# A change to a kernel

A Trainium2 kernel in Tile for eight cores. Each change is traced through the code before it is run; then its result is given, and at the end why.

## The inputs

From the reference program:

~~~python
kernel_name = 'mk_adaln_d1_jaxref_r4_e2a5cf'
~~~

The reference program's inputs, by name, type and shape, before any split over the cores:

~~~text
L0_attn_hidden_states: bfloat16 [4, 1024, 256]
L0_attn_Wq: bfloat16 [1024, 256]
L0_attn_Wk: bfloat16 [1024, 256]
L0_attn_Wv: bfloat16 [1024, 256]
L0_attn_Wa: bfloat16 [16, 256]
L0_attn_ba: bfloat16 [16]
L0_attn_Wb: bfloat16 [16, 256]
L0_attn_bb: bfloat16 [16]
L0_attn_conv_q_w: bfloat16 [1024, 1, 4]
L0_attn_conv_q_b: bfloat16 [1024]
L0_attn_conv_k_w: bfloat16 [1024, 1, 4]
L0_attn_conv_k_b: bfloat16 [1024]
L0_attn_conv_v_w: bfloat16 [1024, 1, 4]
L0_attn_conv_v_b: bfloat16 [1024]
L0_attn_Wg: bfloat16 [1024, 256]
L0_attn_bg: bfloat16 [1024]
L0_attn_Wo: bfloat16 [256, 1024]
L0_ffn_router_w: bfloat16 [8, 256]
L0_ffn_w1: bfloat16 [8, 512, 256]
L0_ffn_b1: bfloat16 [8, 512]
L0_ffn_w2: bfloat16 [8, 256, 512]
L0_ffn_b2: bfloat16 [8, 256]
L0_c: bfloat16 [4, 256]
L0_wmod: bfloat16 [256, 1536]
~~~

## The kernel

This version passes the check below. Lines that stand in the diff are not repeated here, as marked.

~~~python
from concourse import mybir
import concourse.bass as bass
from concourse.kernels.custom_comms import collective
BF = mybir.dt.bfloat16
F32 = mybir.dt.float32
I32 = mybir.dt.int32
ACT = mybir.ActivationFunctionType
ALU = mybir.AluOpType
AX = mybir.AxisListType
def input_shard_spec():
    ab = ("core_a", "core_b")
    return {
        "L0_attn_hidden_states": (ab, None, None),
        "L0_attn_Wq": ("hbm", None),
        "L0_attn_Wk": ("hbm", None),
        "L0_attn_Wv": ("hbm", None),
        "L0_attn_Wg": ("hbm", None),
        "L0_attn_Wa": ("hbm", None),
        "L0_attn_Wb": ("hbm", None),
        "L0_attn_ba": ("hbm",),
        "L0_attn_bb": ("hbm",),
        "L0_attn_conv_q_w": ("hbm", None, None),
        "L0_attn_conv_k_w": ("hbm", None, None),
        "L0_attn_conv_v_w": ("hbm", None, None),
        "L0_attn_conv_q_b": ("hbm",),
        "L0_attn_conv_k_b": ("hbm",),
        "L0_attn_conv_v_b": ("hbm",),
        "L0_attn_bg": ("hbm",),
# ... lines 29 to 36 stand in the diff
    pid = nc.partition_id()
    x_in = ins["L0_attn_hidden_states"]
    NC_, NP, CH = 16, 4, 64
    U = NC_ * NP
    import contextlib
    es = contextlib.ExitStack()
    cst = es.enter_context(tc.sbuf_pool(name="cst", bufs=1))
    big = es.enter_context(tc.sbuf_pool(name="big", bufs=1))
    wk = es.enter_context(tc.sbuf_pool(name="wk", bufs=2))
    ps = es.enter_context(tc.psum_pool(name="ps", bufs=8))
    def psum(shape, dt=F32, name="pt"):
        t = ps.tile([128, 512], F32, name="pt", tag="pt")
        n = 1
        for s in shape[1:]:
            n *= s
        v = t[:] if dt == F32 else t[:].bitcast(dt)
        v = v[:, 0:n]
        if len(shape) == 3:
            v = v.rearrange("p (a b) -> p a b", a=shape[1])
        elif len(shape) == 4:
            v = v.rearrange("p (a b c) -> p a b c", a=shape[1], b=shape[2])
        return v
    def q3(n):
        return ins[f"L0_attn_{n}"].rearrange("(a p) -> a p", p=128)
    xt = big.tile([128, 8, 256], BF, name="xt", tag="xt")
    nc.sync.dma_start(out=xt[:, 0:4], in_=x_in[0, 0:512].rearrange("(a p) d -> p a d", p=128))
    nc.sync.dma_start(out=xt[:, 4:8], in_=x_in[0, 512:1024].rearrange("(a p) d -> p a d", p=128))
    crow = cst.tile([2, 128], BF, name="crow")
    nc.scalar.dma_start(out=crow[:], in_=ins["L0_c"][0].rearrange("(a p) -> a p", p=128))
    wab = cst.tile([16, 256], BF, name="wab")
    nc.scalar.dma_start(out=wab[0:8, :], in_=ins["L0_attn_Wa"][:, :])
    nc.scalar.dma_start(out=wab[8:16, :], in_=ins["L0_attn_Wb"][:, :])
    wmod = big.tile([128, 2, 1536], BF, name="wmod", tag="sA")
    nc.sync.dma_start(out=wmod[:], in_=ins["L0_wmod"].rearrange("(a p) n -> p a n", p=128))
    cw = {}
    for n in "kqv":
        cw[n] = cst.tile([128, 4, 4], BF, name=f"cw{n}")
        nc.scalar.dma_start(out=cw[n][:], in_=ins[f"L0_attn_conv_{n}_w"].rearrange("(a p) o k -> p a (o k)", p=128))
    abb = cst.tile([1, 16], BF, name="abb")
    nc.scalar.dma_start(out=abb[:, 0:8], in_=ins["L0_attn_ba"].rearrange("(o a) -> o a", o=1))
    nc.scalar.dma_start(out=abb[:, 8:16], in_=ins["L0_attn_bb"].rearrange("(o a) -> o a", o=1))
    brow = cst.tile([16, 128], BF, name="brow")
    for i, n in enumerate(["conv_q_b", "conv_k_b", "conv_v_b", "bg"]):
        nc.scalar.dma_start(out=brow[4 * i:4 * i + 4, :], in_=q3(n))
    WT_ = {}
    for n in "kqvg":
        WT_[n] = big.tile([128, 2, 512], BF, name=f"W{n}T", tag=f"W{n}T")
        nc.sync.dma_start_transpose(out=WT_[n][:], in_=ins[f"L0_attn_W{n}"][:, :])
    rwn = cst.tile([8, 256], BF, name="rwn")
    nc.sync.dma_start(out=rwn[:], in_=ins["L0_ffn_router_w"][:, :])
    b1n = cst.tile([32, 128], BF, name="b1n")
    nc.sync.dma_start(out=b1n[:], in_=ins["L0_ffn_b1"].rearrange("e (a p) -> (e a) p", p=128))
    b2n = cst.tile([8, 256], BF, name="b2n")
    nc.sync.dma_start(out=b2n[:], in_=ins["L0_ffn_b2"][:, :])
    hfi = pid % 2
    xo = []
    for h in range(2):
        xo.append(big.tile([128, 2, 256], BF, name=f"xo{h}"))
        nc.sync.dma_start(out=xo[h][:], in_=x_in[0, bass.ds(hfi * 256 + h * 512, 256), :].rearrange("(a p) d -> p a d", p=128))
# ... lines 96 to 105 stand in the diff
                    pattern=[[-1, 128]], channel_multiplier=1)
    identf = cst.tile([128, 128], F32, name="identf")
    V.tensor_copy(identf[:], ident[:])
    id2 = cst.tile([128, 64], BF, name="id2")
    V.tensor_tensor(id2[:], ident[:, 0:64], ident[:, 64:128], op=ALU.add)
    ones = cst.tile([128, 64], BF, name="ones")
    V.memset(ones[:], 1.0)
    zer = cst.tile([128, 64], F32, name="zer")
    V.memset(zer[:], 0.0)
    epsc = cst.tile([128, 1], F32, name="epsc")
    V.memset(epsc[:], 1e-5)
    stmp = cst.tile([128, 32], BF, name="stmp")
    G.memset(stmp[:], 1.0)
    G.affine_select(out=stmp[:], in_=stmp[:], compare_op=ALU.is_ge, fill=0.0, base=0,
                    pattern=[[-4, 32]], channel_multiplier=1)
    G.affine_select(out=stmp[:], in_=stmp[:], compare_op=ALU.is_ge, fill=0.0, base=3,
                    pattern=[[4, 32]], channel_multiplier=-1)
    selc = cst.tile([128, 16], BF, name="selc")
    V.tensor_tensor(selc[:], stmp[:, 0:16], stmp[:, 16:32], op=ALU.add)
    dm = cst.tile([128, 4], F32, name="dm")
    V.tensor_reduce(dm[:], identf[:].rearrange("p (k a) -> p a k", a=4), axis=AX.X, op=ALU.add)
    e63 = cst.tile([128, 2, 64], F32, name="e63")
    V.tensor_copy(e63[:, 0], identf[:, 63:64].to_broadcast([128, 64]))
    V.tensor_copy(e63[:, 1], identf[:, 127:128].to_broadcast([128, 64]))
    def transp(dst, src, rows, cols):
        p = psum([128, rows], BF)
        T.transpose(p[0:cols, 0:rows], src, ident[0:rows, 0:rows])
        V.tensor_copy(dst, p[0:cols, 0:rows])
    cT = cst.tile([128, 2], BF, name="cT")
    csil = cst.tile([2, 128], BF, name="csil")
    S.activation(csil[:], crow[:], ACT.Silu)
    transp(cT[:], csil[:], 2, 128)
    mp = psum([128, 8])
    for w_i, which in enumerate([0, 1, 3, 4]):
        for dt_ in range(2):
            col = which * 256 + dt_ * 128
            for kt in range(2):
                T.matmul(mp[:, w_i * 2 + dt_:w_i * 2 + dt_ + 1], wmod[:, kt, col:col + 128], cT[:, kt:kt + 1],
                         start=(kt == 0), stop=(kt == 1))
    modc = cst.tile([128, 8], F32, name="modc")
    V.tensor_copy(modc[:], mp)
    V.tensor_scalar(modc[:, 2:4], modc[:, 2:4], 1.0, None, ALU.add)
    V.tensor_scalar(modc[:, 6:8], modc[:, 6:8], 1.0, None, ALU.add)
    def layernorm_T(src, nt, dstT, off, sh_i, sc_i):
        mv = wk.tile([128, 8, 2], F32, name="mv")
        for t in range(nt):
            b6 = wk.tile([128, 6], F32, name="b6")
            V.bn_stats(b6[:], src[:, t])
            V.bn_aggr(mv[:, t], b6[:])
        rs = wk.tile([128, 8], F32, name="rs")
        S.activation(rs[:, 0:nt], mv[:, 0:nt, 1], ACT.Sqrt, bias=epsc[:])
        V.reciprocal(rs[:, 0:nt], rs[:, 0:nt])
        for t in range(nt):
            h0 = wk.tile([128, 256], BF, name="h0", bufs=3)
            V.tensor_scalar(h0[:], src[:, t], mv[:, t, 0:1], rs[:, t:t + 1], ALU.subtract, ALU.mult)
            p = psum([128, 2, 128], BF)
            for kt in range(2):
                T.transpose(p[:, kt], h0[:, kt * 128:(kt + 1) * 128], ident[:])
            for kt in range(2):
                dst = dstT[:, kt, off + t * 128:off + (t + 1) * 128]
                if kt == 0:
                    S.activation(dst, p[:, kt], ACT.Identity,
                                 bias=modc[:, sh_i + kt:sh_i + kt + 1], scale=modc[:, sc_i + kt:sc_i + kt + 1])
# ... lines 169 to 175 stand in the diff
    wabT = cst.tile([128, 2, 2, 2, 4], BF, name="wabT")
    for kt in range(2):
        p = psum([128, 16], BF)
        T.transpose(p[:, 0:16], wab[:, kt * 128:(kt + 1) * 128], ident[0:16, 0:16])
# ... lines 180 to 193 stand in the diff
        p = psum([128, 512])
        for kt in range(2):
            T.matmul(p, WT_[n][:, kt, ct * 128:(ct + 1) * 128], hT[:, kt, hf * 512:(hf + 1) * 512],
                     start=(kt == 0), stop=(kt == 1))
        V.tensor_copy(uT[n][:, ct, 3 + hf * 512:3 + (hf + 1) * 512], p)
    def make_dg(n):
        dgs = []
        dga = big.tile([128, 4, 4, 128], BF, name=f"dg{n}", tag={"k": "X", "v": "UW", "q": "Y"}[n])
        for ct in range(4):
            dg = dga[:, ct]
            G.tensor_tensor(dg, ident[:].unsqueeze(1).to_broadcast([128, 4, 128]),
                            cw[n][:, ct].unsqueeze(2).to_broadcast([128, 4, 128]), op=ALU.mult)
            dgs.append(dg)
        return dgs
    def conv(n, dgs, ct, hf):
        p = psum([128, 512])
# ... lines 210 to 216 stand in the diff
        for i in range(len(tiles)):
            if i + 1 < len(tiles):
                proj_u(n, *tiles[i + 1])
            conv(n, dgs, *tiles[i])
    def project_g(hf):
        for ct in range(4):
            p = psum([128, 512])
            for kt in range(2):
                T.matmul(p, WT_["g"][:, kt, ct * 128:(ct + 1) * 128], hT[:, kt, hf * 512:(hf + 1) * 512],
                         start=(kt == 0), stop=(kt == 1))
            S.activation(gT[:, ct, hf * 512:(hf + 1) * 512], p, ACT.Silu, bias=bcol[:, 12 + ct:13 + ct])
    dgk = make_dg("k")
    project("k", [0], dgk)
    layernorm_T(xt[:, 4:8], 4, hT, 512, 0, 2)
    zp = psum([128, 16, 8])
    for c in range(16):
        for r in range(2):
            o = zp[r * 64:(r + 1) * 64, c]
            for kt in range(2):
                T.matmul(o, hT[:, kt, c * 64:(c + 1) * 64], wabT[:, kt, r].rearrange("p a q -> p (a q)"),
                         start=(kt == 0), stop=False)
            T.matmul(o, ones[0:1, 0:64], abbp[:, r].rearrange("p a q -> p (a q)"), start=False, stop=True)
    ab = cst.tile([128, 16, 2, 4], F32, name="ab")
    S.activation(ab[:], zp.rearrange("p c (a q) -> p c a q", a=2), ACT.Sigmoid)
    project("k", [1], dgk)
    al2 = cst.tile([128, 2, 16, 4], F32, name="al2")
    V.tensor_copy(al2[:], ab[:, :, 0].unsqueeze(1).to_broadcast([128, 2, 16, 4]))
    p = psum([128, 128])
    T.transpose(p, al2[:].rearrange("p a c q -> p (a c q)"), identf[:])
    aT = cst.tile([128, 2, 64], F32, name="aT")
    V.tensor_copy(aT[:].rearrange("p a b -> p (a b)"), p)
    aH = cst.tile([128, 2, 64], BF, name="aH")
    V.tensor_copy(aH[:], aT[:])
    V.tensor_tensor(aH[64:128], aT[64:128], aH[64:128], op=ALU.subtract)
    V.memset(aH[:, :, 0:1], 0.0)
    Yx = cst.tile([128, 2, 4, 64], BF, name="Yx")
    for r in range(2):
        V.tensor_tensor(Yx[:, r], aH[:, r].unsqueeze(1).to_broadcast([128, 4, 64]),
                        dm[:].unsqueeze(2).to_broadcast([128, 4, 64]), op=ALU.mult)
    GT = cst.tile([64, 2, 64], F32, name="GT")
    YG = cst.tile([64, 2, 4, 64], BF, name="YG")
    for r in range(2):
        V.tensor_tensor_scan(GT[:, r], aT[0:64, r], zer[0:64], 1.0, ALU.mult, ALU.add)
        V.tensor_tensor(YG[:, r], GT[:, r].unsqueeze(1).to_broadcast([64, 4, 64]),
                        dm[0:64].unsqueeze(2).to_broadcast([64, 4, 64]), op=ALU.mult)
    p = psum([128, 64])
    T.transpose(p, GT[:].rearrange("p a b -> p (a b)"), identf[0:64, 0:64])
    Gam = cst.tile([128, 64], F32, name="Gam")
    V.tensor_copy(Gam[:], p)
    nGam = cst.tile([128, 64], BF, name="nGam")
    V.tensor_scalar(nGam[:], Gam[:], -1.0, None, ALU.mult)
    p = psum([128, 64])
    T.matmul(p, e63[:].rearrange("p a b -> p (a b)"), Gam[:], start=True, stop=True)
    gcb = cst.tile([128, 64], F32, name="gcb")
    V.tensor_copy(gcb[:], p)
    nrm = cst.tile([128, 64], F32, name="nrm")
    rw = cst.tile([128, 64], F32, name="rw")
    def norms(h):
# ... lines 275 to 281 stand in the diff
                    T.matmul(n2[r * 64:(r + 1) * 64, c * 4 + ct:c * 4 + ct + 1],
                             ksq[r * 64:(r + 1) * 64, c * 64:(c + 1) * 64], ones[r * 64:(r + 1) * 64, 0:1],
                             start=True, stop=True)
        us = slice(h * 32, (h + 1) * 32)
        S.activation(nrm[:, us], n2[:, 0:32], ACT.Sqrt)
        V.tensor_scalar(nrm[:, us], nrm[:, us], 1e-12, None, ALU.max)
        V.reciprocal(rw[:, us], nrm[:, us])
        V.tensor_tensor(rw[:, us], rw[:, us], rw[:, us], op=ALU.mult)
        rv = rw[:, us].rearrange("p (c q) -> p c q", q=4)
        V.tensor_tensor(rv, rv, ab[:, h * 8:(h + 1) * 8, 1], op=ALU.mult)
    zm = {}
    LV = [2, 4, 8, 16, 32]
    mtmp = cst.tile([128, 64], BF, name="mtmp")
    for m in LV:
        mtmp = wk.tile([128, 64], BF, name="mtmp")
        G.memset(mtmp[:], -1.0)
        nb = 64 // m
        v = mtmp[:].rearrange("p (b c) -> p b c", c=m)
        G.affine_select(out=v, in_=v, compare_op=ALU.is_ge, fill=0.0, base=-m,
                        pattern=[[-2 * m, nb], [0, m]], channel_multiplier=1)
        G.affine_select(out=v, in_=v, compare_op=ALU.is_ge, fill=0.0, base=2 * m - 1,
                        pattern=[[2 * m, nb], [0, m]], channel_multiplier=-1)
        z = cst.tile([128, 32], BF, name=f"zm{m}")
        V.tensor_tensor(z[:], mtmp[:, 0:32], mtmp[:, 32:64], op=ALU.add)
        zm[m] = z
    ym = cst.tile([128, 64], BF, name="ym")
    ymt = wk.tile([128, 2, 32, 2], BF, name="ymt")
    G.memset(ymt[:], 0.0)
    yv = ymt[:].rearrange("p a b e -> p (a b) e")
# ... lines 311 to 323 stand in the diff
            ug = slice(c2 * 8, c2 * 8 + 8)
            p = psum([128, 2, 256])
            pg = psum([128, 2, 256])
            for k in range(2):
                c = 2 * c2 + k
                for r in range(2):
                    T.matmul(p[r * 64:(r + 1) * 64, k], selc[:, c:c + 1].to_broadcast([128, 64]), Yx[:, r].rearrange("p a b -> p (a b)"),
                             start=True, stop=True)
                    T.matmul(pg[r * 64:(r + 1) * 64, k], selc[0:64, c:c + 1].to_broadcast([64, 64]), YG[:, r].rearrange("p a b -> p (a b)"),
                             start=True, stop=True)
            dw = wk.tile([128, 8, 64], BF, name="dw")
            G.tensor_tensor(dw[:], id2[:].unsqueeze(1).to_broadcast([128, 8, 64]),
# ... lines 336 to 369 stand in the diff
    ZB = {}
    def halves(t, hh, m):
        return t.rearrange("p u (b h c) -> p u b h c", h=2, c=m)[:, :, :, hh]
    def inverse(h):
        X = big.tile([128, 32, 64], BF, name="X", tag="X")
        Y = big.tile([128, 32, 64], BF, name="Y", tag="Y")
        for gi in range(4):
            us = slice(gi * 8, gi * 8 + 8)
            G.tensor_tensor(Y[:, us], BP[h][:, us, 0], ym[:].unsqueeze(1).to_broadcast([128, 8, 64]), op=ALU.mult)
            V.tensor_tensor(Y[:, us], Y[:, us], id2[:].unsqueeze(1).to_broadcast([128, 8, 64]), op=ALU.add)
        for gi in range(2):
            p = psum([128, 16, 64], BF)
            for u in range(16):
                for r in range(2):
                    R = slice(r * 64, (r + 1) * 64)
                    T.transpose(p[R, u], Y[R, gi * 16 + u], ident[R, R])
            S.copy(X[:, gi * 16:gi * 16 + 16], p)
        def zstep(m, gi):
            us = slice(gi * 16, (gi + 1) * 16)
            Xf = halves(X[:, us], 0, m)
            ZB[m, gi] = big.tile([128, 16, 64], BF, name="ZB", tag="ZB", bufs=4)
            G.memset(halves(ZB[m, gi][:], 1, m), 0.0)
            z = psum([128, 16, 32])
            for u in range(16):
                for r in range(2):
                    R = slice(r * 64, (r + 1) * 64)
                    T.matmul(z[R, u].rearrange("p (b c) -> p b c", c=m), BP[h][R, gi * 16 + u, 0], Xf[R, u],
                             start=True, stop=True)
            Zf = halves(ZB[m, gi][:], 0, m)
            if m == 32:
                V.tensor_tensor(Zf[:, :, 0], z, zm[m][:].unsqueeze(1).to_broadcast([128, 16, 32]), op=ALU.mult)
            else:
                V.tensor_tensor(Zf, z.rearrange("p u (b c) -> p u b c", c=m),
                                zm[m][:].rearrange("p (b c) -> p b c", c=m).unsqueeze(1).to_broadcast([128, 16, 32 // m, m]),
                                op=ALU.mult)
        def upd(m, gi):
            us = slice(gi * 16, (gi + 1) * 16)
            Xf, Ys, Zf = halves(X[:, us], 0, m), halves(Y[:, us], 1, m), halves(ZB[m, gi][:], 0, m)
            px = None
            if m < 32:
                px = psum([128, 16, 32])
                pm = px.rearrange("p u (b c) -> p u b c", c=m)
                for u in range(16):
                    for r in range(2):
                        R = slice(r * 64, (r + 1) * 64)
                        T.matmul(pm[R, u], Y[R, gi * 16 + u], Zf[R, u], start=True, stop=True)
                V.tensor_tensor(Xf, Xf, pm, op=ALU.add)
            py = psum([128, 16, 32])
            pm = py.rearrange("p u (b c) -> p u b c", c=m)
            for r in range(2):
                R = slice(r * 64, (r + 1) * 64)
                for uu in range(1):
                    T.matmul(py[R].rearrange("p u (b c) -> p (u b) c", c=m), ident[R, R],
                             Y[R, us].rearrange("p u (b h c) -> p (u b) h c", h=2, c=m)[:, :, 1],
                             start=True, stop=False, skip_group_check=True)
            for u in range(16):
                for r in range(2):
                    R = slice(r * 64, (r + 1) * 64)
                    T.matmul(pm[R, u], ZB[m, gi][R, u], Ys[R, u], start=False, stop=(u == 15), skip_group_check=True)
            S.copy(Ys, pm)
        zstep(2, 0)
        for m in LV:
            zstep(m, 1)
            upd(m, 0)
            if m < 32:
                zstep(m * 2, 0)
# ... lines 436 to 444 stand in the diff
            p = psum([128, 4, 2, 64])
            for u in range(4):
                for r in range(2):
                    R = slice(r * 64, (r + 1) * 64)
                    T.matmul(p[R, u], Y[R, gi * 4 + u], NG[h][R, gi * 4 + u], start=True, stop=True)
            S.copy(UW[:, gi * 4:gi * 4 + 4], p)
        for gi in range(8):
            p = psum([128, 4, 2, 64])
            for u in range(4):
                for r in range(2):
                    R = slice(r * 64, (r + 1) * 64)
# ... lines 456 to 461 stand in the diff
        for cl in range(8):
            c = h * 8 + cl
            sp = psum([128, 4, 64])
            for q in range(4):
                for r in range(2):
                    R = slice(r * 64, (r + 1) * 64)
                    u = cl * 4 + q
                    T.matmul(sp[R, q], BP[h][R, u, 2], UW[R, u, 0], start=(q == 0), stop=False, skip_group_check=True)
            for q in range(4):
                for r in range(2):
                    R = slice(r * 64, (r + 1) * 64)
                    u = cl * 4 + q
                    T.matmul(sp[R, q], MQ[h][R, u, 1], Sst[R, c, q], start=False, stop=(q == 3), skip_group_check=True)
            V.tensor_copy(Sst[:, c + 1], sp)
            if cl % 2 == 0:
                op = psum([128, 4, 2, 64])
            for q in range(4):
                for r in range(2):
                    R = slice(r * 64, (r + 1) * 64)
                    u = cl * 4 + q
                    T.matmul(op[R, q, cl % 2], Sst[R, c, q], MQ[h][R, u, 0], start=True, stop=False, skip_group_check=True)
# ... lines 483 to 489 stand in the diff
    def attn_out(h):
        part = nc.dram_tensor(f"att_part{h}", [512, 256], BF)
        rdd = nc.dram_tensor(f"att_red{h}", [256, 256], BF)
        att = big.tile([128, 4, 256], BF, name=f"att{h}", tag="att")
# ... lines 494 to 500 stand in the diff
        rd[h] = big.tile([128, 2, 256], BF, name=f"rd{h}", tag="WkT")
# ... lines 502 to 508 stand in the diff
        layernorm_T(x1, 2, h2T, 0, 4, 6)
        lp = psum([128, 2, 8])
        for t in range(2):
            for kt in range(2):
                T.matmul(lp[:, t], h2T[:, kt, t * 128:(t + 1) * 128], rwT[:, kt], start=(kt == 0), stop=(kt == 1))
        lg = wk.tile([128, 2, 8], F32, name="lg")
        V.tensor_copy(lg[:], lp)
        m8 = wk.tile([128, 2, 8], F32, name="m8")
        for t in range(2):
            V.max(m8[:, t], lg[:, t])
        msk = wk.tile([128, 2, 8], F32, name="msk")
        V.tensor_tensor(msk[:], lg[:], m8[:, :, 1:2].to_broadcast([128, 2, 8]), op=ALU.is_ge)
        V.tensor_tensor(lg[:], lg[:], m8[:, :, 0:1].to_broadcast([128, 2, 8]), op=ALU.subtract)
        S.activation(lg[:], lg[:], ACT.Exp)
        V.tensor_tensor(lg[:], lg[:], msk[:], op=ALU.mult)
        sm = wk.tile([128, 2], F32, name="sm")
        V.tensor_reduce(sm[:], lg[:], axis=AX.X, op=ALU.add)
        V.reciprocal(sm[:], sm[:])
        cmb = wk.tile([128, 2, 8], BF, name="cmb")
        V.tensor_tensor(cmb[:], lg[:], sm[:].unsqueeze(2).to_broadcast([128, 2, 8]), op=ALU.mult)
        combT = wk.tile([8, 256], BF, name="combT")
        p = psum([128, 2, 128], BF)
# ... lines 531 to 537 stand in the diff
                T.matmul(p[:, k], ident[0:8, e + k:e + k + 1].to_broadcast([8, 128]), combT[:], start=True, stop=True)
            V.tensor_copy(cbc[:, e:e + 2], p)
# ... lines 540 to 546 stand in the diff
                for f in range(2):
                    ft = fp * 2 + f
                    for kt in range(2):
                        T.matmul(p[:, f], w1T[:, e, kt, ft * 128:(ft + 1) * 128], h2T[:, kt], start=(kt == 0), stop=(kt == 1))
                for f in range(2):
                    ft = fp * 2 + f
                    S.activation(mid[:, f], p[:, f], ACT.Gelu, bias=b1c[:, e * 4 + ft:e * 4 + ft + 1])
                V.tensor_tensor(mid[:], mid[:], cbc[:, e].unsqueeze(1).to_broadcast([128, 2, 256]), op=ALU.mult)
# ... lines 555 to 562 stand in the diff
            V.tensor_tensor(tmp[:], fo[t], gate[:, 1], op=ALU.mult)
            V.tensor_tensor(ob[:, t], tmp[:], x1[:, t], op=ALU.add)
        nc.sync.dma_start(out=mine[h][:, :].rearrange("(a p) d -> p a d", p=128), in_=ob[:])
    def gather(h):
        collective(tc, "AllGather", ALU.bypass, [list(range(8))], [mine[h][:, :]], [every[h][:, :, :]])
        o = outs[0].rearrange("b (h f t) d -> h b f t d", h=2, f=2)
        for b in range(4):
            eng = nc.sync if b % 2 == 0 else nc.scalar
            eng.dma_start(out=o[h, b], in_=every[h][2 * b:2 * b + 2, :, :])
    dgv = make_dg("v")
    project("v", [0], dgv)
    norms(0)
    dgq = make_dg("q")
    project("q", [0], dgq)
    gram(0)
    project("v", [1], dgv)
    project("q", [1], dgq)
    Y0 = inverse(0)
    norms(1)
    project_g(0)
    project_g(1)
    gram(1)
    mats(0, Y0)
    b1c = cst.tile([128, 32], F32, name="b1c")
    transp(b1c[:], b1n[:], 32, 128)
    rwT = cst.tile([128, 2, 8], BF, name="rwT")
    for kt in range(2):
        transp(rwT[:, kt], rwn[:, kt * 128:(kt + 1) * 128], 8, 128)
    gate = cst.tile([128, 2, 256], F32, name="gate")
    for i, which in enumerate([2, 5]):
        p = psum([128, 256])
        for kt in range(2):
            T.matmul(p, cT[:, kt:kt + 1].to_broadcast([128, 128]), wmod[:, kt, which * 256:(which + 1) * 256],
                     start=(kt == 0), stop=(kt == 1))
        sg = wk.tile([128, 256], F32, name="sg", tag="ftmp")
        V.tensor_scalar(sg[:], p, 0.0, 2.0, ALU.is_ge, ALU.mult)
        V.tensor_scalar(sg[:], sg[:], -1.0, None, ALU.add)
        S.activation(gate[:, i], p, ACT.Abs)
        V.tensor_scalar(gate[:, i], gate[:, i], 0.25, None, ALU.max)
        V.tensor_tensor(gate[:, i], gate[:, i], sg[:], op=ALU.mult)
# ... lines 603 to 617 stand in the diff
~~~

## The check

Each version is built for the chip and then run in the instruction-level simulator with its race detector on. The run must end, and the outputs must be finite and agree with the reference within bounds. A version can fail by a data race, a semaphore race, a deadlock, NaN or inf, wrong values, a read of memory that it has not written, or a refusal by the build. The simulator fills memory that was never written with NaN and refuses most reads of bytes that still belong to an earlier tile. Tile gives a tile its slot at its first write; tiles of one tag take their slots in the order in which the code first writes them, while other ready work may be reordered; a deadlock over slots is found when the kernel is built.

## Change 1, to the kernel above

~~~diff
--- before.py
+++ after.py
@@ -29,8 +29,8 @@
         "L0_attn_Wo": (None, "hbm"),
         "L0_c": (ab, None),
     }
-def bc(ap, shape):
-    return ap.to_broadcast(shape)
+CLIP = 5.0
+THR = 5.0
 def kernel(tc, ins, outs):
     nc = tc.nc
     V, S, G, T = nc.vector, nc.scalar, nc.gpsimd, nc.tensor
@@ -96,10 +96,12 @@
     WoT = big.tile([128, 4, 256], BF, name="WoT")
     nc.sync.dma_start_transpose(out=WoT[:], in_=ins["L0_attn_Wo"][:, :])
     w1T = big.tile([128, 8, 2, 512], BF, name="w1T")
-    w2T = big.tile([128, 8, 4, 256], BF, name="w2T")
+    w2a = big.tile([128, 4, 4, 256], BF, name="w2a")
     for e in range(8):
         nc.sync.dma_start_transpose(out=w1T[:, e], in_=ins["L0_ffn_w1"][e])
-        nc.sync.dma_start_transpose(out=w2T[:, e], in_=ins["L0_ffn_w2"][e])
+        if e < 4:
+            nc.sync.dma_start_transpose(out=w2a[:, e], in_=ins["L0_ffn_w2"][e])
+    w2T = [w2a, None]
     ident = cst.tile([128, 128], BF, name="ident")
     V.memset(ident[:], 0.0)
     G.affine_select(out=ident[:], in_=ident[:], compare_op=ALU.not_equal, fill=1.0, base=0,
@@ -169,7 +171,7 @@
                 else:
                     V.tensor_scalar(dst, p[:, kt], modc[:, sc_i + kt:sc_i + kt + 1], modc[:, sh_i + kt:sh_i + kt + 1],
                                     ALU.mult, ALU.add)
-    hT = big.tile([128, 2, 1024], BF, name="hT")
+    hT = big.tile([128, 2, 1024], BF, name="hT", tag="hT")
     layernorm_T(xt[:, 0:4], 4, hT, 0, 0, 2)
     bcol = cst.tile([128, 16], F32, name="bcol")
     transp(bcol[:], brow[:], 16, 128)
@@ -180,14 +182,14 @@
         V.tensor_copy(wabT[:, kt].rearrange("p r a q -> p a q r"), p[:, 0:16].rearrange("p (a q r) -> p a q r", a=2, r=2))
     abbp = cst.tile([1, 2, 2, 4], BF, name="abbp")
     V.tensor_copy(abbp[:].rearrange("p r a q -> p a q r"), abb[:].rearrange("p (a q r) -> p a q r", a=2, r=2))
-    KQ = big.tile([128, 4, 2, 1024], BF, name="KQ")
-    vT = big.tile([128, 4, 1024], BF, name="vT", tag="vT")
+    KQ = [big.tile([128, 4, 2, 512], BF, name=f"KQ_{h}", tag=f"KQ{h}") for h in range(2)]
+    vT = [big.tile([128, 4, 512], BF, name=f"vT_{h}", tag=f"vT{h}") for h in range(2)]
     gT = big.tile([128, 4, 1024], BF, name="gT")
     uT = {}
     for n, tg in (("k", "NG1"), ("q", "BP1"), ("v", "MQ1")):
         uT[n] = big.tile([128, 4, 1028], BF, name=f"u{n}", tag=tg)
         V.memset(uT[n][:, :, 0:3], 0.0)
-    dst_of = {"k": lambda ct, ts: KQ[:, ct, 0, ts], "q": lambda ct, ts: KQ[:, ct, 1, ts], "v": lambda ct, ts: vT[:, ct, ts]}
+    dst_of = {"k": lambda ct, hf: KQ[hf][:, ct, 0], "q": lambda ct, hf: KQ[hf][:, ct, 1], "v": lambda ct, hf: vT[hf][:, ct]}
     bi_of = {"q": 0, "k": 1, "v": 2}
     nev = [0]
     def proj_u(n, ct, hf):
@@ -210,7 +212,7 @@
         for j in range(4):
             T.matmul(p, dgs[ct][:, j], uT[n][:, ct, hf * 512 + j:hf * 512 + j + 512], start=(j == 0), stop=(j == 3))
         bi = bi_of[n]
-        S.activation(dst_of[n](ct, slice(hf * 512, (hf + 1) * 512)), p, ACT.Silu, bias=bcol[:, bi * 4 + ct:bi * 4 + ct + 1])
+        S.activation(dst_of[n](ct, hf), p, ACT.Silu, bias=bcol[:, bi * 4 + ct:bi * 4 + ct + 1])
     def project(n, hfs, dgs):
         tiles = [(ct, hf) for hf in hfs for ct in range(4)]
         proj_u(n, *tiles[0])
@@ -275,7 +277,7 @@
         n2 = psum([128, 64])
         for ct in range(4):
             ksq = wk.tile([128, 512], BF, name="ksq", tag="kr")
-            kk = KQ[:, ct, 0, h * 512:(h + 1) * 512]
+            kk = KQ[h][:, ct, 0]
             G.tensor_tensor(ksq[:], kk, kk, op=ALU.mult)
             for c in range(8):
                 for r in range(2):
@@ -311,13 +313,16 @@
     G.affine_select(out=yv[:, :, 1], in_=yv[:, :, 1], compare_op=ALU.not_equal, fill=-1.0, base=0,
                     pattern=[[-2, 64]], channel_multiplier=1)
     V.tensor_tensor(ym[:].rearrange("p (b e) -> p b e", e=2), ymt[:, 0], ymt[:, 1], op=ALU.add)
-    BP, NG, MQ = [], [], []
-    for h in range(2):
-        BP.append(None), NG.append(None), MQ.append(None)
+    BP, NG, MQ, Dh, AB = ([None, None] for _ in range(5))
+    kap = cst.tile([128, 64], F32, name="kap")
+    kqd = [nc.dram_tensor(f"kqd{h}", [128, 4, 2, 512], BF) for h in range(2)]
     def gram(h):
         BP[h] = big.tile([128, 32, 3, 64], BF, name=f"BP_{h}", tag=f"BP{h}")
         NG[h] = big.tile([128, 32, 2, 64], BF, name=f"NG_{h}", tag=f"NG{h}")
         MQ[h] = big.tile([128, 32, 2, 64], BF, name=f"MQ_{h}", tag=f"MQ{h}")
+        Dh[h] = big.tile([128, 32, 64], BF, name=f"D_{h}", tag=("xt", "vT0")[h])
+        AB[h] = big.tile([128, 32, 2, 64], BF, name=f"AB_{h}", tag=("AB0", "KQ0")[h])
+        nc.sync.dma_start(out=kqd[h][:, :, :, :], in_=KQ[h][:])
         for cc in range(4):
             c2 = h * 4 + cc
             ul = slice(cc * 8, cc * 8 + 8)
@@ -336,34 +341,37 @@
                             rw[:, ug].unsqueeze(2).to_broadcast([128, 8, 64]), op=ALU.mult)
             G.tensor_tensor(MQ[h][:, ul, 1], id2[:].unsqueeze(1).to_broadcast([128, 8, 64]),
                             gcb[:, ug].unsqueeze(2).to_broadcast([128, 8, 64]), op=ALU.mult)
-            D = wk.tile([128, 8, 64], BF, name="D", bufs=2)
-            V.tensor_tensor_scan(D[:].rearrange("p a b -> p (a b)"), p.rearrange("p a b -> p (a b)"),
+            D = Dh[h][:, ul]
+            V.tensor_tensor_scan(D.rearrange("p a b -> p (a b)"), p.rearrange("p a b -> p (a b)"),
                                  dw[:].rearrange("p a b -> p (a b)"), 0.0, ALU.mult, ALU.add)
             for k in range(2):
                 c = 2 * c2 + k
+                cx = slice((cc * 2 + k) * 64, (cc * 2 + k + 1) * 64)
                 g = psum([128, 4, 2, 64])
                 for q in range(4):
                     for r in range(2):
                         R = slice(r * 64, (r + 1) * 64)
-                        T.matmul(g[R, q], KQ[R, q, 0, c * 64:(c + 1) * 64], KQ[R, q, :, c * 64:(c + 1) * 64],
+                        T.matmul(g[R, q], KQ[h][R, q, 0, cx], KQ[h][R, q, :, cx],
                                  start=True, stop=True)
                 V.tensor_tensor(BP[h][:, cc * 8 + k * 4:cc * 8 + k * 4 + 4, 0:2], g,
                                 D[:, k * 4:(k + 1) * 4].unsqueeze(2).to_broadcast([128, 4, 2, 64]), op=ALU.mult)
             for k in range(2):
                 c = 2 * c2 + k
-                V.tensor_tensor(MQ[h][:, cc * 8 + k * 4:cc * 8 + k * 4 + 4, 0], KQ[:, :, 1, c * 64:(c + 1) * 64],
+                V.tensor_tensor(MQ[h][:, cc * 8 + k * 4:cc * 8 + k * 4 + 4, 0], KQ[h][:, :, 1, (cc * 2 + k) * 64:(cc * 2 + k + 1) * 64],
                                 pg[:, k].rearrange("p (q t) -> p q t", q=4), op=ALU.mult)
             pk = psum([128, 8, 64], BF)
             pv = psum([128, 8, 64], BF)
             for k in range(2):
-                c = 2 * c2 + k
+                cx = slice((cc * 2 + k) * 64, (cc * 2 + k + 1) * 64)
                 for q in range(4):
                     for r in range(2):
                         R = slice(r * 64, (r + 1) * 64)
-                        T.transpose(pk[R, k * 4 + q], KQ[R, q, 0, c * 64:(c + 1) * 64], ident[R, R])
-                        T.transpose(pv[R, k * 4 + q], vT[R, q, c * 64:(c + 1) * 64], ident[R, R])
+                        T.transpose(pk[R, k * 4 + q], KQ[h][R, q, 0, cx], ident[R, R])
+                        T.transpose(pv[R, k * 4 + q], vT[h][R, q, cx], ident[R, R])
             kr = wk.tile([128, 8, 64], BF, name="kr")
             S.copy(kr[:], pk)
+            S.activation(AB[h][:, ul, 1], pk, ACT.Abs)
+            V.tensor_reduce(kap[:, ug], AB[h][:, ul, 1], axis=AX.X, op=ALU.max)
             V.tensor_tensor(BP[h][:, ul, 2], pk, D[:, :, 63:64].to_broadcast([128, 8, 64]), op=ALU.mult)
             G.tensor_tensor(NG[h][:, ul, 1], kr[:], nGam[:, ug].unsqueeze(2).to_broadcast([128, 8, 64]), op=ALU.mult)
             V.tensor_tensor(NG[h][:, ul, 0], pv, nrm[:, ug].unsqueeze(2).to_broadcast([128, 8, 64]), op=ALU.mult)
@@ -436,9 +444,11 @@
             upd(m, 1)
         return Y
     Sst_ = [None]
-    yg = [None]
+    yg = [None, None]
     UWs = [None, None]
+    WTs = [None, None]
     def mats(h, Y):
+        WTs[h] = big.tile([128, 32, 64], BF, name="WTt", tag="X")
         UW = big.tile([128, 32, 2, 64], BF, name="UW", tag="UW")
         UWs[h] = UW
         for gi in range(8):
@@ -456,6 +466,14 @@
                     T.matmul(p[R, u], UW[R, gi * 4 + u, 1], BP[h][R, gi * 4 + u, 1:3], start=True, stop=True)
             mq = MQ[h][:, gi * 4:gi * 4 + 4]
             V.tensor_tensor(mq, mq, p, op=ALU.add)
+    def mats_b(h, Y):
+        for gi in range(4):
+            p = psum([128, 8, 64])
+            for u in range(8):
+                for r in range(2):
+                    R = slice(r * 64, (r + 1) * 64)
+                    T.matmul(p[R, u], NG[h][R, gi * 8 + u, 1], Y[R, gi * 8 + u], start=True, stop=True)
+            S.copy(WTs[h][:, gi * 8:gi * 8 + 8], p)
     def scan(h):
         UW = UWs[h]
         Sst = Sst_[0]
@@ -483,7 +501,140 @@
                     T.matmul(op[R, q, cl % 2], UW[R, u, 0], BP[h][R, u, 1], start=False, stop=True, skip_group_check=True)
             if cl % 2 == 1:
                 ts = slice((c - 1) * 64, (c + 1) * 64)
-                V.tensor_tensor(yg[0][:, :, ts], op.rearrange("p q k t -> p q (k t)"), gT[:, :, ts], op=ALU.mult)
+                tl = slice((cl - 1) * 64, (cl + 1) * 64)
+                V.tensor_tensor(yg[h][:, :, tl], op.rearrange("p q k t -> p q (k t)"), gT[:, :, ts], op=ALU.mult)
+    onesf = cst.tile([128, 64], F32, name="onesf")
+    V.memset(onesf[:], 1.0)
+    flags = [None, None]
+    def bound(h):
+        UW, Sst = UWs[h], Sst_[0]
+        us = slice(h * 32, h * 32 + 32)
+        rc = wk.tile([128, 32, 2], F32, name="rc", bufs=1)
+        for cc in range(4):
+            ul = slice(cc * 8, cc * 8 + 8)
+            up = psum([128, 8, 64])
+            for r in range(2):
+                R = slice(r * 64, (r + 1) * 64)
+                T.matmul(up[R], ident[R, R], UW[R, ul, 0], start=True, stop=False, skip_group_check=True)
+            for k in range(8):
+                for r in range(2):
+                    R = slice(r * 64, (r + 1) * 64)
+                    T.matmul(up[R, k], WTs[h][R, cc * 8 + k], Sst[R, h * 8 + cc * 2 + k // 4, k % 4], start=False, stop=(k == 7),
+                             skip_group_check=True)
+            ua = wk.tile([128, 8, 64], BF, name="ua", tag="kr")
+            S.activation(ua[:], up, ACT.Abs)
+            mu = wk.tile([128, 8], F32, name="mu")
+            V.tensor_reduce(mu[:], ua[:], axis=AX.X, op=ALU.max)
+            G.tensor_tensor(AB[h][:, ul, 0], ua[:], kap[:, h * 32 + cc * 8:h * 32 + cc * 8 + 8].unsqueeze(2).to_broadcast([128, 8, 64]),
+                            op=ALU.mult)
+            G.tensor_tensor(AB[h][:, ul, 1], AB[h][:, ul, 1], mu[:].unsqueeze(2).to_broadcast([128, 8, 64]), op=ALU.mult)
+            for j in range(2):
+                pb = psum([128, 4, 2, 64])
+                for k in range(4):
+                    u = cc * 8 + j * 4 + k
+                    for r in range(2):
+                        R = slice(r * 64, (r + 1) * 64)
+                        T.matmul(pb[R, k], Dh[h][R, u], AB[h][R, u], start=True, stop=True)
+                V.tensor_reduce(rc[:, cc * 8 + j * 4:cc * 8 + j * 4 + 4], pb, axis=AX.X, op=ALU.max)
+        sm = wk.tile([128, 32], F32, name="smx", bufs=1)
+        V.tensor_reduce(sm[:], Sst[:, h * 8:h * 8 + 8].rearrange("p c q i -> p (c q) i"), axis=AX.X, op=ALU.max,
+                        apply_absolute_value=True)
+        p = psum([128, 128])
+        T.transpose(p[0:32], sm[:], identf[:])
+        s2 = wk.tile([32, 2], F32, name="s2", bufs=1)
+        V.tensor_reduce(s2[:], p[0:32].rearrange("p (r j) -> p r j", r=2), axis=AX.X, op=ALU.max)
+        p = psum([128, 32])
+        for r in range(2):
+            T.matmul(p[r * 64:(r + 1) * 64], s2[:, r:r + 1].to_broadcast([32, 64]), identf[0:32, 0:32], start=True, stop=True)
+        tb = wk.tile([128, 32], F32, name="tb", bufs=1)
+        V.tensor_tensor(tb[:], p, Gam[:, us], op=ALU.mult)
+        V.tensor_tensor(sm[:], rc[:, :, 0], rc[:, :, 1], op=ALU.min)
+        V.tensor_tensor(tb[:], tb[:], sm[:], op=ALU.add)
+        V.tensor_scalar(tb[:], tb[:], THR, 0.5, ALU.is_le, ALU.is_lt)
+        bad = wk.tile([128, 8], F32, name="bad", bufs=1)
+        V.tensor_reduce(bad[:], tb[:].rearrange("p (c q) -> p c q", q=4), axis=AX.X, op=ALU.add)
+        p = psum([128, 8])
+        T.matmul(p[0:1], onesf[:, 0:1], bad[:], start=True, stop=True)
+        fl = cst.tile([1, 9], F32, name=f"fl{h}")
+        V.tensor_copy(fl[:, 0:8], p[0:1])
+        V.tensor_reduce(fl[:, 8:9], p[0:1], axis=AX.X, op=ALU.add)
+        fli = cst.tile([1, 1], I32, name=f"fli{h}")
+        V.tensor_copy(fli[:], fl[:, 8:9])
+        flags[h] = (fl, fli)
+    def guard(h):
+        fl, fli = flags[h]
+        Sst = Sst_[0]
+        fv = nc.values_load(fli[0:1, 0:1], min_val=0, max_val=65536, skip_runtime_bounds_check_because="a count")
+        with tc.If(fv > 0):
+            sc = [big.tile([128, 2, 4, 64], F32, name=f"sc{i}", tag="ZB", bufs=4) for i in range(4)]
+            sd = big.tile([128, 2, 4, 64], F32, name="sd", tag="att")
+            S32, K32 = sc[0][:, 0], sc[0][:, 1]
+            Q32, Abc = sc[1][:, 0], sc[1][:, 1]
+            Wk, m1 = sc[2][:, 0], sc[2][:, 1]
+            z, zmx = sc[3][:, 0], sc[3][:, 1]
+            yo, wv = sd[:, 0], sd[:, 1]
+            kqc = big.tile([128, 4, 2, 64], BF, name="kqc", tag="WgT")
+            dirty = cst.tile([128, 1], F32, name=f"dirty{h}")
+            run = cst.tile([1, 1], F32, name=f"run{h}")
+            runi = cst.tile([1, 1], I32, name=f"runi{h}")
+            V.memset(dirty[:], 0.0)
+            for cl in range(8):
+                c = h * 8 + cl
+                V.tensor_tensor(run[:], fl[:, cl:cl + 1], dirty[0:1], op=ALU.add)
+                V.tensor_copy(runi[:], run[:])
+                rv = nc.values_load(runi[0:1, 0:1], min_val=0, max_val=65536, skip_runtime_bounds_check_because="a count")
+                with tc.If(rv > 0):
+                    nc.sync.dma_start(out=kqc[:], in_=kqd[h][:, :, :, cl * 64:(cl + 1) * 64])
+                    V.tensor_copy(K32, kqc[:, :, 0])
+                    V.tensor_copy(Q32, kqc[:, :, 1])
+                    V.tensor_copy(S32, Sst[:, c])
+                    V.memset(zmx, 0.0)
+                    for src, dst in ((ab[:, c, 0], Abc), (rw[:, c * 4:c * 4 + 4], Wk)):
+                        V.tensor_tensor(m1, id2[:].unsqueeze(1).to_broadcast([128, 4, 64]),
+                                        src.unsqueeze(2).to_broadcast([128, 4, 64]), op=ALU.mult)
+                        p = psum([128, 4, 64])
+                        for r in range(2):
+                            R = slice(r * 64, (r + 1) * 64)
+                            T.matmul(p[R], onesf[R], m1[R], start=True, stop=True)
+                        V.tensor_copy(dst, p)
+                    V.tensor_tensor(Wk, Wk, K32, op=ALU.mult)
+                    with tc.For_i(0, 64) as t:
+                        ic = wk.tile([128, 1], BF, name="ic")
+                        V.tensor_copy(ic[:], id2[:, bass.ds(t, 1)])
+                        kc, qc = wv[:, 0, 0:4], wv[:, 0, 4:8]
+                        V.tensor_copy(kc.unsqueeze(2), K32[:, :, bass.ds(t, 1)])
+                        V.tensor_copy(qc.unsqueeze(2), Q32[:, :, bass.ds(t, 1)])
+                        pu = psum([128, 4, 64])
+                        pv = psum([128, 4, 64])
+                        for r in range(2):
+                            R = slice(r * 64, (r + 1) * 64)
+                            T.matmul(pv[R], ic[R].to_broadcast([64, 64]), NG[h][R, cl * 4:cl * 4 + 4, 0],
+                                     start=True, stop=True)
+                            for q in range(4):
+                                T.matmul(pu[R, q], kc[R, q:q + 1].to_broadcast([64, 64]), S32[R, q],
+                                         start=True, stop=True)
+                        V.tensor_tensor(m1, pu, Abc[:, :, bass.ds(t, 1)].to_broadcast([128, 4, 64]), op=ALU.mult)
+                        V.tensor_tensor(m1, pv, m1, op=ALU.subtract)
+                        V.tensor_tensor(m1, m1, Wk[:, :, bass.ds(t, 1)].to_broadcast([128, 4, 64]), op=ALU.mult)
+                        V.tensor_tensor(z, S32, Abc[:, :, bass.ds(t, 1)].to_broadcast([128, 4, 64]), op=ALU.mult)
+                        V.tensor_tensor(z, z, m1, op=ALU.add)
+                        V.tensor_scalar(S32, z, CLIP, -CLIP, ALU.min, ALU.max)
+                        V.tensor_tensor(z, z, z, op=ALU.mult)
+                        V.tensor_tensor(zmx, zmx, z, op=ALU.max)
+                        po = psum([128, 4])
+                        for r in range(2):
+                            R = slice(r * 64, (r + 1) * 64)
+                            for q in range(4):
+                                T.matmul(po[R, q:q + 1], S32[R, q], qc[R, q:q + 1], start=True, stop=True)
+                        V.tensor_copy(yo[:, :, bass.ds(t, 1)], po.unsqueeze(2))
+                    V.tensor_copy(Sst[:, c + 1], S32)
+                    V.tensor_tensor(yg[h][:, :, cl * 64:(cl + 1) * 64], yo, gT[:, :, c * 64:(c + 1) * 64], op=ALU.mult)
+                    V.tensor_scalar(zmx, zmx, CLIP * CLIP, None, ALU.is_gt)
+                    zr = wv[:, 0, 0:1]
+                    V.tensor_reduce(zr, zmx.rearrange("p q i -> p (q i)"), axis=AX.X, op=ALU.add)
+                    p = psum([128, 1])
+                    T.matmul(p[0:1], onesf[:, 0:1], zr, start=True, stop=True)
+                    V.tensor_tensor(dirty[0:1], dirty[0:1], p[0:1], op=ALU.add)
     red = []
     rd, x1 = [None] * 2, [None] * 2
     PAIRS = [[0, 1], [2, 3], [4, 5], [6, 7]]
@@ -494,7 +645,7 @@
         for t in range(4):
             p = psum([128, 256])
             for q in range(4):
-                T.matmul(p, yg[0][:, q, h * 512 + t * 128:h * 512 + (t + 1) * 128], WoT[:, q], start=(q == 0), stop=(q == 3))
+                T.matmul(p, yg[h][:, q, t * 128:(t + 1) * 128], WoT[:, q], start=(q == 0), stop=(q == 3))
             V.tensor_tensor(att[:, t], p, gate[:, 0], op=ALU.mult)
         nc.sync.dma_start(out=part[:, :].rearrange("(a p) d -> p a d", p=128), in_=att[:])
         collective(tc, "ReduceScatter", ALU.add, PAIRS, [part[:, :]], [rdd[:, :]])
@@ -502,7 +653,7 @@
         nc.sync.dma_start(out=rd[h][:], in_=rdd[:, :].rearrange("(a p) d -> p a d", p=128))
     mine = [nc.dram_tensor(f"mine{h}", [256, 256], BF) for h in range(2)]
     every = [nc.dram_tensor(f"every{h}", [8, 256, 256], BF) for h in range(2)]
-    def moe(h):
+    def moe_a(h, n0):
         x1 = big.tile([128, 2, 256], F32, name="x1", tag="WqT")
         V.tensor_tensor(x1[:], xo[h][:], rd[h][:], op=ALU.add)
         h2T = big.tile([128, 2, 256], BF, name="h2T", tag="WvT")
@@ -531,7 +682,7 @@
         for t in range(2):
             T.transpose(p[0:8, t], cmb[:, t], ident[:])
         V.tensor_copy(combT[:], p[0:8].rearrange("p a b -> p (a b)"))
-        cbc = big.tile([128, 8, 256], BF, name="cbc", tag="xt")
+        cbc = big.tile([128, 8, 256], BF, name="cbc", tag="hT")
         for e in range(0, 8, 2):
             p = psum([128, 2, 256])
             for k in range(2):
@@ -540,7 +691,12 @@
         fo = [psum([128, 256]) for _ in range(2)]
         for t in range(2):
             T.matmul(fo[t], combT[:, t * 128:(t + 1) * 128], b2n[:], start=True, stop=False)
-        for e in range(8):
+        st = dict(h=h, x1=x1, h2T=h2T, cbc=cbc, fo=fo)
+        moe_e(st, 0, n0)
+        return st
+    def moe_e(st, e0, e1):
+        h2T, cbc, fo = st["h2T"], st["cbc"], st["fo"]
+        for e in range(e0, e1):
             for fp in range(2):
                 p = psum([128, 2, 256])
                 mid = wk.tile([128, 2, 256], BF, name="mid", bufs=3)
@@ -555,8 +711,11 @@
                 for f in range(2):
                     ft = fp * 2 + f
                     for t in range(2):
-                        T.matmul(fo[t], mid[:, f, t * 128:(t + 1) * 128], w2T[:, e, ft], start=False,
+                        T.matmul(fo[t], mid[:, f, t * 128:(t + 1) * 128], w2T[e // 4][:, e % 4, ft], start=False,
                                  stop=(e == 7 and ft == 3))
+    def moe_b(st, n0):
+        moe_e(st, n0, 8)
+        h, x1, fo = st["h"], st["x1"], st["fo"]
         ob = big.tile([128, 2, 256], BF, name=f"ob{h}")
         for t in range(2):
             tmp = wk.tile([128, 256], F32, name="ftmp")
@@ -603,15 +762,26 @@
     Sst = big.tile([128, 17, 4, 64], BF, name="Sst", tag="sA")
     Sst_[0] = Sst
     V.memset(Sst[:, 0], 0.0)
-    yg[0] = big.tile([128, 4, 1024], BF, name="yg", tag="vT")
+    yg[0] = big.tile([128, 4, 512], BF, name="yg0", tag="vT1")
     scan(0)
+    mats_b(0, Y0)
+    bound(0)
+    w2T[1] = big.tile([128, 4, 4, 256], BF, name="w2b", tag="KQ1")
+    for e in range(4, 8):
+        nc.sync.dma_start_transpose(out=w2T[1][:, e - 4], in_=ins["L0_ffn_w2"][e])
+    Y1 = inverse(1)
+    guard(0)
     attn_out(0)
-    Y1 = inverse(1)
+    yg[1] = big.tile([128, 4, 512], BF, name="yg1", tag="xt")
     mats(1, Y1)
     scan(1)
+    mats_b(1, Y1)
+    bound(1)
+    st0 = moe_a(0, 4)
+    guard(1)
     attn_out(1)
-    moe(0)
+    moe_b(st0, 4)
     gather(0)
-    moe(1)
+    moe_b(moe_a(1, 4), 4)
     gather(1)
     es.close()
~~~

### Trace

1. Hunks, in order.
   - `bc` is replaced by constants `CLIP`, `THR`.
   - `w2T` becomes `w2a` (experts 0–3) plus a later half.
   - `hT` gets tag `hT`.
   - `KQ` and `vT` split per half under tags `KQ0/KQ1`, `vT0/vT1`, and `dst_of` follows.
   - `norms` reads `KQ[h]`.
   - `gram` gains `Dh`, `AB`, `kap` and a DRAM copy `kqd`.
   - `mats` names `WTt` (tag `X`), and `mats_b` fills it.
   - `scan` writes `yg[h]`.
   - `bound` and `guard` are new.
   - `attn_out` reads `yg[h]`.
   - `moe` splits into `moe_a`/`moe_e`/`moe_b`, with `cbc` on tag `hT`.
   - The tail is reordered.

2. Index change of the halves. Does a chunk still meet its columns? For h=0, cc=0, k=0, `cx` is 0:64; for cc=1, k=1 it is 192:256; for h=1, cc=3, k=1 it is 448:512 of `KQ[1]`, which was 960:1024 before. `dst_of[n](ct, hf)` gives `[128, 512]`, the width of `p`. `gram(0)` reads k, q and v of half 0, and `project("v",[0])`, `project("q",[0])` stand before it. The indices agree.

3. One-slot tags, by first write.
   - `xt`: xt, D_0 (gram 0), yg1 (scan 1). D_0 is last read in `bound(0)`, before scan(1).
   - `vT0`: vT_0, then D_1 in gram(1); vT_0 is last read in gram(0).
   - `vT1`: vT_1, last read in gram(1), then yg0 in scan(0).
   - `KQ0`: KQ_0, then AB_1. `KQ1`: KQ_1, then w2b, both 8192 bytes; the copy into `kqd[1]` and gram(1) precede w2b.
   - `hT`: hT is last read by `project_g(1)`, then cbc.
   - `X`: dgk, X, WTt, X, WTt. WTt is named in `mats` but first written in `mats_b(0)`, after inverse(0), and read in `bound(0)` before `inverse(1)` writes X.
   
   Y0 is still needed by `mats_b(0, Y0)`, and Y1 comes later. UW0 is last read in `bound(0)`, before `mats(1)`. No cycle appears.

4. Tags across `guard` and `moe`. `sc` tiles are 2·4·64·4 = 2048 bytes, the same as `ZB` (16·64·2). Four of them meet `bufs=4`, and guard(0) follows `inverse(1)`, so all ZB tiles of both inversions come earlier. `sd` is 2048 bytes, as is `att`; the order sd, att0, sd, att1 is sequential. `kqc` follows `WgT`'s last read in `project_g`. `rd[1]` on `WkT` comes after `moe_a(0,4)` has added `rd[0]` into x1. `x1`, `h2T` and `cbc` of h=1 come after `moe_b(st0, 4)`. Nothing waits on a later holder.

5. PSUM slots: can `fo` starve `guard(1)`? `fo` holds two of eight banks from `moe_a(0,4)` to `moe_b`. Inside guard a trip of `t` uses pu, pv and po, and the remaining six cover that. Each `fo` owns a bank, so no other `start=True` clears its bits. The partial sum continues with `start=False` at experts 4–7.

6. Space. `w2T` loses 8192 bytes, `AB0` adds 8192; KQ and vT keep their sums. The `D` pair (2048) leaves `wk`. The new small tiles (rc 256, smx and tb 128 each, kap and onesf 256 each, the rest tens of bytes) are less than that. Growth is not positive.

7. `gram` additions. `S.activation(AB[h][:, ul, 1], pk, ACT.Abs)` covers all 32 units over cc 0..3, and `kap[:, ug]` with ug = c2*8 covers columns 0..63. `D` is now a view: slicing and merging 8×64 stay contiguous. Three readers of `pk` on two engines share a bank, but Tile serializes same-bank pairs of engines.

8. `bound`. `up[R]` is seeded by `ident[R,R]` on `UW[R, ul, 0]`, 8·64 = 512 columns, one bank. It then adds `WTs` against `Sst[R, h*8+cc*2+k//4, k%4]`; for cc=3, k=7, h=0 that is chunk 7, q 3, matching u=31. The r=1 matmuls use rows and columns 64–127. Since the skill page on PSUM makes row tiles collide per bank × quadrant, r=0 and r=1 on disjoint quadrants are safe. `pb` is 4·2·64 = 512 floats, and `rc` slices take `[128,4,2]`.

   The row-0 pair `s2[:, r:r+1].to_broadcast([32, 64])` uses one row tile twice with different output halves. `rc`, `sm`, `tb` and `bad` are fully written before being read. GpSimd operands `ua`, `kap`, `AB`, `mu` are all SBUF. `fl` columns 0..8 are all written.

9. `guard` values, should a flag be raised. `Abc` is ones times diag(alpha), so it holds alpha[t] on every partition of its half; `Wk` becomes rw·k with rw = beta/norm². `pv` is row t of `NG[...,0]`, which holds v·nrm. The update is a·S + (beta k/nrm²)(v·nrm − a·kᵀS), the delta rule with normalized k. `po` is S32ᵀq, in the layout of `op`. As `gram` writes it, `MQ[...,0]` is q times Gamma with no further scale, so the outputs agree. For t=0, 31, 63, column t of `yo` is written, so all 64 are written before `yg` reads them. `Sst[:, c + 1]` is replaced before `scan(1)` or the next chunk reads it.

10. `guard` legality. pu and pv are each the only PSUM input of their Vector operation. The fp32 matmuls pair fp32 with fp32: kc with S32, S32 with qc, onesf with m1 and with zr. `ic` and NG are both bf16. PSUM outputs are `F32`. `kqc` is loaded by a DMA from `kqd[h]`, written in `gram(h)`; Tile orders the DRAM pair as it does `part`. If a branch is skipped, does any later line read its tiles? Only Sst and yg survive the outer `If`, and `scan` wrote both; `dirty`, read after the inner one, has its memset. Vector inputs such as `dirty[0:1]` and `fl` start at partition 0. A reader cannot be met unwritten.

11. Control flow. `If` blocks are scheduled as discrete units, and the loop back edge is a full barrier, so one trip's kc overwrite cannot pass the previous trip's matmuls. Cores may differ in taking the branch, but no collective stands inside it. The argument names of `values_load` and the reduce option `apply_absolute_value=True` cannot be checked from the printed lines.

12. `w2T[e // 4][:, e % 4, ft]`: experts 0–3 read w2a, while `moe_b(st, 4)` reads w2b, filled by `for e in range(4, 8)` before. `w2T[1]` is set before any use. The new transposes may stand near collectives, but Tile serializes those. `bc` is called in no printed line.

13. Weighing: no fault was followed to a failure. The riskiest access is the `sc`/`sd` tiles first written inside nested conditionals on `ZB` and `att`; it is closed by `Y1 = inverse(1)` preceding `guard(0)` and by every guard tile being written before it is read. The remaining doubt is the builder's handling of the nested `If`/`For_i`. The forecast is that the version passes.

Verdict before the run: it passes the check (chance of passing: 69 in 100).

### Result

The version deadlocked.

~~~text
concourse.bass_interp.DeadlockException: Deadlock detected!
Tile pt_6101 (needed by I-6074, BassTileConditionalBlock from kernel.py::568) is waiting for a slot of tag 'pt' (without tag= or offset=, a tile's tag is its name) of pool 'ps' (bufs=8); only 2 of that tag's slots are held (by pt_5959, pt_5960), but this control-flow block can't start until as many are free as its body uses.
If the tiles on a line above must be live at the same time, raise bufs= for their tag or give some of them another tag.
Core 0, ins I-6719, InstMatmult from kernel.py::648 deadlocked waiting for instruction I-6237, InstTensorTensor from kernel.py::631 to complete in instruction I-6719
Core 0, ins I-6719, InstMatmult from kernel.py::648 deadlocked waiting for instruction I-6158, InstTensorTensor from kernel.py::631 to complete in instruction I-6719
Core 0, ins I-6719, InstMatmult from kernel.py::648 deadlocked waiting for instruction I-6636, InstMatmult from kernel.py::636 to start in instruction I-6719
Core 0, ins I-6719, InstMatmult from kernel.py::648 deadlocked waiting for instruction I-6478, InstMatmult from kernel.py::636 to start in instruction I-6719
Core 0, ins I-6719, InstMatmult from kernel.py::648 deadlocked waiting for instruction I-6241, InstMatmult from 
~~~

## Trying a fix

The message, cut at its end, says that the conditional block I-6074 needs slots of `pt` in pool `ps` (bufs=8) while pt_5959 and pt_5960 hold two. Only `guard` builds conditionals. `st0 = moe_a(0, 4)` writes the two `fo` tiles before `guard(1)`, and `moe_b(st0, 4)` releases them after it. The outer `If` in `guard` is one unit: eight chunks, each naming two `p`, then `pu`, `pv`, `po` and a last `p`, 48 tiles. They rotate through all eight slots, likely the count demanded; six are free. Step 5 counted only one trip's live tiles. The change's tail order set this off; `guard(0)` has no live `fo`. A repair can keep `fo` outside the tag that the block claims. A separate tag keeps the order; moving `moe_a` behind `guard(1)` would give it up.

~~~diff
--- before.py
+++ after.py
@@ -44,5 +44,5 @@
     big = es.enter_context(tc.sbuf_pool(name="big", bufs=1))
     wk = es.enter_context(tc.sbuf_pool(name="wk", bufs=2))
-    ps = es.enter_context(tc.psum_pool(name="ps", bufs=8))
+    ps = es.enter_context(tc.psum_pool(name="ps", bufs=6))
     def psum(shape, dt=F32, name="pt"):
         t = ps.tile([128, 512], F32, name="pt", tag="pt")
@@ -689,5 +689,5 @@
                 T.matmul(p[:, k], ident[0:8, e + k:e + k + 1].to_broadcast([8, 128]), combT[:], start=True, stop=True)
             V.tensor_copy(cbc[:, e:e + 2], p)
-        fo = [psum([128, 256]) for _ in range(2)]
+        fo = [ps.tile([128, 512], F32, name="fo", tag="fo", bufs=2)[:, 0:256] for _ in range(2)]
         for t in range(2):
             T.matmul(fo[t], combT[:, t * 128:(t + 1) * 128], b2n[:], start=True, stop=False)
~~~

Six `pt` banks and two `fo` banks make eight. At `guard(1)` all six `pt` slots can become free while `fo` keeps its sums. The widest printed use is five, in `gram` (`p`, `pg`, `g`, `pk`, `pv`); a trip of `guard` needs three. The second `moe_a` takes `fo` after `moe_b(st0, 4)` releases it. The risks are a left-out line that keeps more than six tiles live, and a race or wrong value that the deadlock hid. Passing is somewhat likelier. Chance of passing: 72 in 100.

The patched version passed the check.

The run confirms that the block can start once `fo` no longer holds `pt` slots, and that six `pt` banks suffice for this kernel, left-out lines included; the patched version was not run on a chip. The two runs together show that the block asks for no fixed number of slots: with `bufs=8` the six free ones were not enough, and with `bufs=6` six are. That fits a need of every slot of the tag, since the body names 48 tiles; it is inferred from the two runs. The patch cures the fault for the check and keeps the order of the tail. It gives up two banks of rotation for every other `psum` tile. No other printed accumulator is held across `guard`.

## Why change 1 failed

`moe_b` stands after the block and `attn_out(1)` and needs `pt` tiles of its own, which take their slots in the order in which the code first writes them, so the holder could not let go first. Before the change no printed line put a conditional between the first write of `fo` and its last read, so its two banks only narrowed the rotation.

On a chip. The build stops while the instructions are being ordered, so no program exists and nothing reaches a chip.

The trace in hindsight. Step 5 asked the right question and closed it wrongly: "Inside guard a trip of `t` uses pu, pv and po, and the remaining six cover that." It assumed that slots are taken and returned within the block as in straight code.

Step 11 stated that `If` blocks are scheduled as discrete units but never carried this to slots. The need of such a unit is weighed before it starts, against all that is still held outside. Step 4's "Nothing waits on a later holder" checked the SBUF tags and left `pt` out. Step 13 then named the `sc`/`sd` tiles on `ZB` and `att` as the riskiest access, although the tile that the message names as waiting is of tag `pt`. The patched version leaves the body of `guard` as it was and passes with six `pt` slots, none of them held by `fo`.

To carry over. When a change adds an `If` or loop body under Tile, count the tiles of each tag that the whole body names, not only those live in one trip. The runs here fit a need that is capped at `bufs`: a body that names more tiles than the tag has slots can still start, as the patched one does, when no slot of the tag is held open across the block. Compare that need with `bufs` less the tiles held open that the body itself does not use. A tile such as an accumulator whose last use comes after the block counts as held.
